# Banded graph adjacency with a runtime edge-reach test, and node degrees computed in column form

A Trainium2 kernel in raw Bass, reviewed for correctness before it was run.

## The reference

~~~python
import numpy as np
import jax
import jax.numpy as jnp
def _softmax(x, axis=-1):
    return jax.nn.softmax(x, axis=axis)
def _gelu(x):
    return jax.nn.gelu(x, approximate=True)
def _silu(x):
    return jax.nn.silu(x)
def _sigmoid(x):
    return jax.nn.sigmoid(x)
def _layernorm(x, axis=-1, eps=1e-05):
    m = jnp.mean(x, axis=axis, keepdims=True)
    v = jnp.var(x, axis=axis, keepdims=True)
    return (x - m) / jnp.sqrt(v + eps)
def _scatter_add(tgt, idx, src, axis=0):
    return tgt.at[idx].add(src)
def _segment_sum(src, seg, n):
    return jax.ops.segment_sum(src, seg, n)
kernel_name = 'mk_early_fusion_d1_tok_img256_r4_0eaefa'
def setup_inputs(seed: int=0):
    np.random.seed(seed)
    _w = jnp.asarray
    def _rec_inputs():
        import jax
        import jax.numpy as jnp
        _rk = jax.random.key(seed)
        x = 7.57192e-06 + 1.00007 * jax.random.normal(jax.random.fold_in(_rk, 1), (16, 3, 224, 224), jnp.float32)
        txt = 0.00191194 + 0.0219993 * jax.random.normal(jax.random.fold_in(_rk, 2), (16, 32, 64), jnp.float32)
        return (x, txt)
    x, txt = _rec_inputs()
    def _L0_tok_setup():
        import jax, jax.numpy as jnp
        import numpy as np
        import math
        GRID = 28
        NUM_PATCHES = GRID * GRID
        PATCH = 8
        IN_CH = 3
        HIDDEN = 64
        BATCH = 64
        def build_grid_edges():
            edges = []
            for i in range(GRID):
                for j in range(GRID):
                    cur = i * GRID + j
                    if j < GRID - 1:
                        edges.append([cur, cur + 1])
                    if i < GRID - 1:
                        edges.append([cur, cur + GRID])
            e = np.asarray(edges, dtype=np.int32).T
            e = np.concatenate([e, e[::-1]], axis=1)
            return jnp.asarray(e)
        def sin_positional_encoding(n, d):
            pos = jnp.arange(n, dtype=jnp.float32)[:, None]
            div = jnp.exp(jnp.arange(0, d, 2, dtype=jnp.float32) * (-math.log(10000.0) / d))
            pe = jnp.zeros((n, d), dtype=jnp.float32)
            pe = pe.at[:, 0::2].set(jnp.sin(pos * div))
            pe = pe.at[:, 1::2].set(jnp.cos(pos * div))
            return pe
        key = jax.random.key(seed)
        ks = jax.random.split(key, 8)
        s = 0.02
        return {'x': jax.random.normal(ks[0], (BATCH, IN_CH, 224, 224), dtype=jnp.float32), 'W_embed': jax.random.normal(ks[1], (IN_CH * PATCH * PATCH, HIDDEN), dtype=jnp.float32) * s, 'b_embed': jax.random.normal(ks[2], (HIDDEN,), dtype=jnp.float32) * s, 'W_gcn': jax.random.normal(ks[3], (3, HIDDEN, HIDDEN), dtype=jnp.float32) * s, 'b_gcn': jax.random.normal(ks[4], (3, HIDDEN), dtype=jnp.float32) * s, 'W_out': jax.random.normal(ks[5], (HIDDEN, 64), dtype=jnp.float32) * s, 'b_out': jax.random.normal(ks[6], (64,), dtype=jnp.float32) * s, 'edge_index': build_grid_edges()}
    _L0_tok_all = _L0_tok_setup()
    _L0_tok_in = {k: v for k, v in _L0_tok_all.items() if k in ('W_embed', 'b_embed', 'W_gcn', 'b_gcn', 'W_out', 'b_out', 'edge_index')}
    del _L0_tok_all
    def _L0_attn_setup():
        import jax, jax.numpy as jnp
        import numpy as np
        HEADS = 8
        DIM = 64
        DIM_HEAD = 64
        DH = DIM_HEAD // HEADS
        SCALE = DIM_HEAD ** (-0.5)
        LN_EPS = 1e-05
        key = jax.random.key(seed)
        k1, k2, k3 = jax.random.split(key, 3)
        b, n = (8, 2048)
        x = jax.random.normal(k1, (b, n, DIM), dtype=jnp.float32)
        Wqkv = jax.random.normal(k2, (DIM, 3 * DIM_HEAD), dtype=jnp.float32) * 0.02
        Wout = jax.random.normal(k3, (DIM_HEAD, DIM), dtype=jnp.float32) * 0.02
        bout = jnp.zeros((DIM,), dtype=jnp.float32)
        gamma = jnp.ones((DIM,), dtype=jnp.float32)
        beta = jnp.zeros((DIM,), dtype=jnp.float32)
        return {'x': x, 'Wqkv': Wqkv, 'Wout': Wout, 'bout': bout, 'gamma': gamma, 'beta': beta}
    _L0_attn_all = _L0_attn_setup()
    _L0_attn_in = {k: v for k, v in _L0_attn_all.items() if k in ('Wqkv', 'Wout', 'bout', 'gamma', 'beta')}
    del _L0_attn_all
    def _L0_ffn_setup():
        import jax, jax.numpy as jnp
        import numpy as np
        B, S, H, F, E, K = (8, 1024, 64, 128, 16, 2)
        EPS = 1e-05
        key = jax.random.key(seed)
        ks = jax.random.split(key, 9)
        sc = 0.02
        return {'x': jax.random.normal(ks[0], (B, S, H), dtype=jnp.float32), 'gate_w': jax.random.normal(ks[1], (H, E), dtype=jnp.float32) * sc, 'gate_b': jnp.zeros((E,), dtype=jnp.float32), 'w1': jax.random.normal(ks[2], (E, H, F), dtype=jnp.float32) * sc, 'b1': jnp.zeros((E, F), dtype=jnp.float32), 'w2': jax.random.normal(ks[3], (E, F, H), dtype=jnp.float32) * sc, 'b2': jnp.zeros((E, H), dtype=jnp.float32), 'gamma': jnp.ones((H,), dtype=jnp.float32), 'beta': jnp.zeros((H,), dtype=jnp.float32)}
    _L0_ffn_all = _L0_ffn_setup()
    _L0_ffn_in = {k: v for k, v in _L0_ffn_all.items() if k in ('gate_w', 'gate_b', 'w1', 'b1', 'w2', 'b2', 'gamma', 'beta')}
    del _L0_ffn_all
    return {'x': x, 'txt': txt, 'L0_tok_W_embed': _L0_tok_in['W_embed'], 'L0_tok_b_embed': _L0_tok_in['b_embed'], 'L0_tok_W_gcn': _L0_tok_in['W_gcn'], 'L0_tok_b_gcn': _L0_tok_in['b_gcn'], 'L0_tok_W_out': _L0_tok_in['W_out'], 'L0_tok_b_out': _L0_tok_in['b_out'], 'L0_tok_edge_index': _L0_tok_in['edge_index'], 'L0_attn_Wqkv': _L0_attn_in['Wqkv'], 'L0_attn_Wout': _L0_attn_in['Wout'], 'L0_attn_bout': _L0_attn_in['bout'], 'L0_attn_gamma': _L0_attn_in['gamma'], 'L0_attn_beta': _L0_attn_in['beta'], 'L0_ffn_gate_w': _L0_ffn_in['gate_w'], 'L0_ffn_gate_b': _L0_ffn_in['gate_b'], 'L0_ffn_w1': _L0_ffn_in['w1'], 'L0_ffn_b1': _L0_ffn_in['b1'], 'L0_ffn_w2': _L0_ffn_in['w2'], 'L0_ffn_b2': _L0_ffn_in['b2'], 'L0_ffn_gamma': _L0_ffn_in['gamma'], 'L0_ffn_beta': _L0_ffn_in['beta']}
def reference(x, txt, L0_tok_W_embed, L0_tok_b_embed, L0_tok_W_gcn, L0_tok_b_gcn, L0_tok_W_out, L0_tok_b_out, L0_tok_edge_index, L0_attn_Wqkv, L0_attn_Wout, L0_attn_bout, L0_attn_gamma, L0_attn_beta, L0_ffn_gate_w, L0_ffn_gate_b, L0_ffn_w1, L0_ffn_b1, L0_ffn_w2, L0_ffn_b2, L0_ffn_gamma, L0_ffn_beta):
    import jax
    import jax.numpy as jnp
    def _L0_tok_ref(x, W_embed, b_embed, W_gcn, b_gcn, W_out, b_out, edge_index):
        import jax, jax.numpy as jnp
        import numpy as np
        import math
        GRID = 28
        NUM_PATCHES = GRID * GRID
        PATCH = 8
        IN_CH = 3
        HIDDEN = 64
        BATCH = 64
        def build_grid_edges():
            edges = []
            for i in range(GRID):
                for j in range(GRID):
                    cur = i * GRID + j
                    if j < GRID - 1:
                        edges.append([cur, cur + 1])
                    if i < GRID - 1:
                        edges.append([cur, cur + GRID])
            e = np.asarray(edges, dtype=np.int32).T
            e = np.concatenate([e, e[::-1]], axis=1)
            return jnp.asarray(e)
        def sin_positional_encoding(n, d):
            pos = jnp.arange(n, dtype=jnp.float32)[:, None]
            div = jnp.exp(jnp.arange(0, d, 2, dtype=jnp.float32) * (-math.log(10000.0) / d))
            pe = jnp.zeros((n, d), dtype=jnp.float32)
            pe = pe.at[:, 0::2].set(jnp.sin(pos * div))
            pe = pe.at[:, 1::2].set(jnp.cos(pos * div))
            return pe
        B = x.shape[0]
        N = NUM_PATCHES
        p = x.reshape(B, IN_CH, GRID, PATCH, GRID, PATCH)
        p = p.transpose(0, 2, 4, 1, 3, 5).reshape(B, N, IN_CH * PATCH * PATCH)
        h = p @ W_embed + b_embed + sin_positional_encoding(N, HIDDEN)[None]
        src, dst = (edge_index[0], edge_index[1])
        deg = jnp.zeros((N,), dtype=h.dtype).at[dst].add(1.0) + 1.0
        dinv = deg ** (-0.5)
        enorm = (dinv[src] * dinv[dst])[None, :, None]
        snorm = (1.0 / deg)[None, :, None]
        for i in range(3):
            hw = h @ W_gcn[i]
            agg = hw * snorm
            agg = agg.at[:, dst].add(hw[:, src] * enorm)
            h = jax.nn.relu(agg + b_gcn[i])
        return h @ W_out + b_out
    def _L0_attn_ref(x, Wqkv, Wout, bout, gamma, beta):
        import jax, jax.numpy as jnp
        import numpy as np
        HEADS = 8
        DIM = 64
        DIM_HEAD = 64
        DH = DIM_HEAD // HEADS
        SCALE = DIM_HEAD ** (-0.5)
        LN_EPS = 1e-05
        b, n, c = x.shape
        qkv = x @ Wqkv
        qkv = qkv.reshape(b, n, 3, HEADS, DH).transpose(2, 0, 3, 1, 4)
        q, k, v = (qkv[0], qkv[1], qkv[2])
        k = jax.nn.softmax(k, axis=-2)
        q = q * SCALE
        A = jnp.einsum('bhid,bhie->bhde', k, q)
        out = jnp.einsum('bhjd,bhde->bhje', v, A)
        out = out.reshape(b, n, c)
        out = out @ Wout + bout
        mu = jnp.mean(out, axis=-1, keepdims=True)
        var = jnp.var(out, axis=-1, keepdims=True)
        out = (out - mu) * jax.lax.rsqrt(var + LN_EPS) * gamma + beta
        return out
    def _L0_ffn_ref(x, gate_w, gate_b, w1, b1, w2, b2, gamma, beta):
        import jax, jax.numpy as jnp
        import numpy as np
        B, S, H, F, E, K = (8, 1024, 64, 128, 16, 2)
        EPS = 1e-05
        gate_logits = x @ gate_w + gate_b
        topk_vals, topk_idx = jax.lax.top_k(gate_logits, K)
        topk_w = jax.nn.softmax(topk_vals, axis=-1)
        h = jax.nn.relu(jnp.einsum('bsh,ehf->bsef', x, w1) + b1)
        expert_out = jnp.einsum('bsef,efh->bseh', h, w2) + b2
        sel = jnp.take_along_axis(expert_out, topk_idx[:, :, :, None], axis=2)
        moe = jnp.sum(topk_w[..., None] * sel, axis=2)
        y = x + moe
        mu = jnp.mean(y, axis=-1, keepdims=True)
        var = jnp.var(y, axis=-1, keepdims=True)
        return (y - mu) / jnp.sqrt(var + EPS) * gamma + beta
    h = _L0_tok_ref(x, L0_tok_W_embed, L0_tok_b_embed, L0_tok_W_gcn, L0_tok_b_gcn, L0_tok_W_out, L0_tok_b_out, L0_tok_edge_index)
    h = jnp.concatenate([h, txt], axis=1)
    h = h + _L0_attn_ref(_layernorm(h, axis=-1), L0_attn_Wqkv, L0_attn_Wout, L0_attn_bout, L0_attn_gamma, L0_attn_beta)
    h = h + _L0_ffn_ref(_layernorm(h, axis=-1), L0_ffn_gate_w, L0_ffn_gate_b, L0_ffn_w1, L0_ffn_b1, L0_ffn_w2, L0_ffn_b2, L0_ffn_gamma, L0_ffn_beta)
    return h
_drawn_inputs = setup_inputs
def setup_inputs(seed=0):
    import zlib
    import numpy as np
    out = dict(_drawn_inputs(seed))
    spreads = {'L0_attn_bout': (0.0, 0.1),
     'L0_attn_gamma': (1.0, 0.2),
     'L0_attn_beta': (0.0, 0.442),
     'L0_ffn_gate_b': (0.0, 0.1),
     'L0_ffn_b1': (0.0, 0.8),
     'L0_ffn_b2': (0.0, 0.8),
     'L0_ffn_gamma': (1.0, 0.546),
     'L0_ffn_beta': (0.0, 0.554)}
    factors = {'x': 8.0,
     'txt': 8.0,
     'L0_tok_W_embed': 8.0,
     'L0_tok_b_embed': 8.0,
     'L0_tok_W_gcn': 8.0,
     'L0_tok_b_gcn': 6.748,
     'L0_tok_W_out': 8.0,
     'L0_attn_Wqkv': 4.914,
     'L0_attn_Wout': 3.849,
     'L0_ffn_w1': 7.538,
     'L0_ffn_w2': 5.092,
     'L0_tok_b_out': 8.0}
    for name, (base, spread) in spreads.items():
        noise = np.random.default_rng([zlib.crc32(name.encode()), seed]).standard_normal(out[name].shape)
        drawn = base * np.exp(spread * noise) if base else spread * noise
        out[name] = jnp.asarray(drawn.astype(out[name].dtype))
    for name, factor in factors.items():
        out[name] = (out[name] * factor).astype(out[name].dtype)
    return out
~~~

## The kernel before

This version passed the check below.

Parts that the change does not touch are left out, as marked.

~~~python
from contextlib import ExitStack
import math
import numpy as np
import concourse.bass as bass
from concourse import mybir
from concourse.alu_op_type import AluOpType as ALU
ACT = mybir.ActivationFunctionType
AX = mybir.AxisListType
F32 = mybir.dt.float32
F16 = mybir.dt.float16
BF16 = mybir.dt.bfloat16
I32 = mybir.dt.int32
GRID, PATCH, CH = 28, 8, 3
NODES = GRID * GRID
D = 64
TXT = 32
SEQ = NODES + TXT
IMAGES = 16
PAIRS = IMAGES // 2
HEADS, DH = 8, 8
TB = 112
NB = NODES // TB
TOK = SEQ // HEADS
NC = SEQ // TOK
LASTIMG = NODES - (NC - 1) * TOK
HALF = NODES // 2
RUN = PATCH // 2
KE = 2 * 2 * CH * PATCH
LAYERS = 3
EXPERTS, FF = 16, 128
GROUP = 4 * TOK
STEPS = 4 * EXPERTS
UNITS = STEPS // 2
EPS = 1e-5
SCALE = float(D) ** -0.5
TINY = 2.0 ** -60
HUGE = 3.0e38
def front_schedule():
    steps = []
    steps += [("embed", "pe", 0), ("embed", "pe", 1), ("embed_copy", "dve", 0)]
    for layer in range(LAYERS):
        steps.append(("node_mix", "pe", layer))
        steps.append(("node_copy", "dve", layer))
        steps.append(("aggregate", "pe", layer))
        steps.append(("graph_relu", "act", layer))
    steps += [("tokens", "pe", 0), ("tokens_copy", "dve", 0)]
    steps += [("ln_center", "dve", 0), ("ln_square", "act", 0), ("ln_var", "dve", 0), ("ln_rstd", "pool", 0),
              ("ln_apply", "dve", 0)]
    steps += [("x1_turn", "pe", 0), ("x1_copy", "act", 0), ("keys", "pe", 0), ("keys_max", "dve", 0),
              ("keys_exp", "act", 0), ("keys_turn", "pe", 0), ("keys_copy", "dve", 0), ("kx", "pe", 0),
# ... lines 51 to 53 left out
              ("attn_bias", "dve", 0)]
    steps += [("ln_center", "dve", 1), ("ln_square", "act", 1), ("ln_var", "dve", 1), ("ln_rstd", "pool", 1),
              ("ln_apply", "dve", 1), ("residual", "pool", 0)]
    steps += [("ln_center", "dve", 2), ("ln_square", "act", 2), ("ln_var", "dve", 2), ("ln_rstd", "pool", 2),
              ("ln_apply", "dve", 2)]
    steps += [("x2_split", "dve", 0), ("x2_turn", "pe", 0), ("x2_copy", "act", 0), ("logits", "pe", 0),
# ... lines 60 to 62 left out
def build(nc, x, txt, W_embed, b_embed, W_gcn, b_gcn, W_out, b_out, edges, Wqkv, Wout, bout, ga, ba,
          gate_w, gate_b, w1, b1, w2, b2, gf, bf, c_ident, c_iota, c_node, c_mask, c_pos, out):
    E = edges.shape[1]
    EP = 126
    EC = E // EP
    assert EP * EC == E
    with ExitStack() as ctx:
        def sb(name, shape, dt=F32):
            return ctx.enter_context(nc.sbuf_tensor(name, shape, dt))
        def sem(name):
            return ctx.enter_context(nc.semaphore(name))
        F = ctx.enter_context(nc.psum_tensor("front", [128, 4, 512], F32))
        Z = ctx.enter_context(nc.psum_tensor("hidden_ps", [128, 2, 512], F32))
        O = ctx.enter_context(nc.psum_tensor("expert_ps", [128, 2, 512], F32))
# ... lines 77 to 89 left out
        wvT = sb("wvT", [128, 128])
        watt = sb("watt", [128, 128])
        bg_rows = sb("bg_rows", [LAYERS, 2, D])
        bg = sb("bg", [128, LAYERS])
        btok = sb("btok", [TOK, D])
        batt = sb("batt", [TOK, D])
        ga_b = sb("ga_b", [TOK, D])
        ba_b = sb("ba_b", [TOK, D])
        gf_b = sb("gf_b", [TOK, D])
        bf_b = sb("bf_b", [TOK, D])
        gateb = sb("gateb", [TOK, EXPERTS])
        rev = sb("rev", [TOK, EXPERTS])
        mhalf = sb("mhalf", [128, NODES])
        gw = sb("gw", [128, EXPERTS])
        gwr = sb("gwr", [128, 2, EXPERTS])
        gw3 = sb("gw3", [128, 3, EXPERTS], BF16)
        w1max = sb("w1max", [FF, EXPERTS])
        w1pow = sb("w1pow", [FF, EXPERTS])
        w1inv = sb("w1inv", [FF, EXPERTS])
        w1s = sb("w1s", [128, 2, EXPERTS, FF], F16)
        b1n = sb("b1n", [EXPERTS, FF])
        b1s = sb("b1s", [FF, EXPERTS])
        w2s = sb("w2s", [FF, EXPERTS, D])
        b2d = sb("b2d", [128, NC, D])
        adj = sb("adj", [TB, NB, NODES])
        eidx = sb("eidx", [EP, 2, EC], I32)
        ef = sb("ef", [EP, 2, EC])
        shared = [[sb("shared_0", [128, EC * NODES]), 0], [sb("shared_1", [128, 10216]), 0]]
        alone = []
        def carve(area, shape, dt=F32):
            n = int(np.prod(shape[1:])) * (4 if dt == F32 else 2) // 4
            v = area[0][0:shape[0], area[1]:area[1] + n]
# ... lines 122 to 124 left out
            names = "abcde"[:len(shape) - 1]
            return v.rearrange(f"p ({' '.join(names)}) -> p {' '.join(names)}", **dict(zip(names, shape[1:])))
        def over(shape, dt=F32):
            n = int(np.prod(shape[1:])) * (4 if dt == F32 else 2) // 4
            for area in shared:
                if area[1] + n <= area[0].shape[1]:
                    return carve(area, shape, dt)
            alone.append(sb(f"alone_{len(alone)}", shape, dt))
            return alone[-1]
        hot = carve(shared[0], [EP, 2, EC, NODES], BF16)
        self_hot = carve(shared[1], [TB, NB, NODES], BF16)
        w1n = carve(shared[1], [D, EXPERTS, FF])
        w1sc = carve(shared[1], [FF, EXPERTS, D])
        w1T = carve(shared[1], [FF, 2, EXPERTS, 2, D], F16)
        deg = carve(shared[1], [TB, NODES])
        iota = carve(shared[1], [128, NODES])
        dinv = carve(shared[1], [TB, NODES])
        for area in shared:
            area[1] = 0
        ones = sb("ones", [128, 128], BF16)
        dsrc = sb("dsrc", [TB, NB])
        xt = sb("xt", [KE, GRID, GRID * PATCH])
        X = over([TB, NB, 2 * D])
        H = over([128, NODES])
        hL = sb("hL", [TOK, NC, 2, D])
        hb = over([TOK, NC, 2, D])
        xc = over([TOK, 2 * NC, D])
        sq = over([TOK, 2 * NC, D])
        st = sb("st", [TOK, LAYERS, 5, 2 * NC])
        x1 = over([TOK, NC, 2, D])
        x1T = over([128, NC, TOK])
        kneg = sb("kneg", [128, 1])
        ksum = sb("ksum", [128, 1])
        kinv = sb("kinv", [128, 1])
        ET = over([128, NC, TOK])
# ... lines 160 to 186 left out
        fin = over([TOK, 2, NC, D])
        s_const = sem("const_loaded")
        s_wz = sem("weights_zeroed")
        s_w = sem("weights_loaded")
        s_edge = sem("edges_loaded")
        s_wx = sem("expert_weights_loaded")
        s_ef = sem("edges_float")
        s_hot = sem("one_hots")
        s_oned = sem("ones_set")
        s_turn = sem("weights_turned")
        s_wcopy = sem("turned_copied")
        s_inv = sem("powers_inverted")
        s_posb = sem("pos_biased")
        s_w1t = sem("w1_turned")
        s_w1c = sem("w1_scaled")
        s_w1p = sem("w1_split_turned")
        s_w1s = sem("w1_ready")
        s_gw = sem("gate_weights_split")
        s_degs = sem("degree_sums")
        s_deg = sem("degrees")
        s_dinv = sem("degree_roots")
        s_dsrc = sem("source_roots")
        s_cnt = sem("edge_counts")
        s_adj = sem("adjacency")
        s_half = sem("exponent_set")
        counts = {
            "x_in": 192, "txt_in": 32, "embedded": 2, "embed": 2, "mixed": 6, "nodes": 6,
            "aggregated": 6, "graph": 6, "tokens_ps": 2, "tokens": 3, "stat": 9, "centred": 3, "squared": 3,
            "variance": 3, "rstd": 3, "normed": 3, "x1_turned": 2, "x1T_ready": 2, "keys_ps": 1, "kmax": 1,
            "kexp": 1, "keys_turned": 2, "keys_ready": 2, "kx_ps": 1, "kx_ready": 1, "kq_ps": 1, "kq_ready": 2,
            "vkq_ps": 1, "vkq_ready": 1, "heads_ps": 2, "heads_a": 1, "heads_b": 1, "heads_turned": 2,
            "zT_ready": 2, "attn_ps": 2, "attn": 2, "gam": 1, "hbeta": 1, "hres": 1, "x2_parts": 2, "x2_turned": 2, "x2T_ready": 2,
            "logits_ps": 2, "top2": 16, "top2b": 1, "top2_exp": 1, "gates": 4, "gates_turned": 1, "gates_ready": 1, "bias2_ps": 2,
            "base": 2,
            "hidden_ps": STEPS, "hidden": STEPS, "outputs_ps": UNITS, "gated": UNITS, "added": UNITS - 4,
            "folded": 4, "summed": 4, "f_stat": 6, "f_centred": 2, "f_squared": 2, "f_variance": 2, "f_rstd": 2,
            "f_normed": 2, "f_gamma": 2, "f_beta": 2, "final": 2, "stored": 32,
        }
        sems = {k: sem("s_" + k) for k in counts}
        def after(eng, name, p, k):
            v = p * counts[name] + k
# ... lines 228 to 240 left out
        def _(sp):
            def row_bc(dst, src, n):
                return sp.dma_start(dst[0:TOK, :], src.partition_broadcast(TOK))
            sp.dma_start(eidx[:], edges.rearrange("a (p j) -> p a j", j=EC)).then_inc(s_edge, 16)
            for d, s in ((iota, c_iota), (node, c_node), (ident, c_ident), (mask, c_mask), (pos, c_pos)):
                sp.dma_start(d[:], s).then_inc(s_const, 16)
# ... lines 247 to 302 left out
            sp.wait_ge(sems["stored"], 32 * PAIRS)
        def run(eng, name, front_step, ffn_step, ffn_end=None):
            steps = front_schedule()
            def body(front, par, ffn, fpar):
# ... lines 307 to 314 left out
            body(1, 1, 0, 0)
            with eng.Fori(0, (PAIRS - 2) // 2) as i:
                body(2 * i + 2, 0, 2 * i + 1, 1)
                body(2 * i + 3, 1, 2 * i + 2, 0)
            body(None, None, PAIRS - 1, 1)
        NW = 2 * 11 + 7
        @block.tensor
        def _(pe):
            mm, tr = pe.matmul, pe.transpose
            pe.wait_ge(s_const, 80)
            pe.wait_ge(s_w, 16 * NW)
            pe.wait_ge(s_wx, 16 * (3 + NC))
            tr(F[:, 0, 192:320], wv[:], ident[:])
            tr(F[:, 0, 320:336], b1n[:], ident[0:EXPERTS, 0:EXPERTS])
            tr(F[:, 0, 336:336 + LAYERS], bg_rows[:].rearrange("l b d -> l (b d)"), ident[0:LAYERS, 0:LAYERS]
               ).then_inc(s_turn, 1)
            for e in range(EXPERTS):
                t = tr(Z[:, e // 8, D * (e % 8):D * (e % 8 + 1)], w1n[:, e, :], ident[0:D, 0:D])
            t.then_inc(s_w1t, 1)
            pe.wait_ge(s_oned, 1)
            pe.wait_ge(s_hot, 2)
            pe.wait_ge(s_wcopy, 3)
            for h in range(2):
                for j in range(EC):
                    m = mm(F[0:TB, h, 0:HALF], ones[0:EP, 0:TB], hot[:, 1, j, HALF * h:HALF * (h + 1)],
                           start=(j == 0), stop=(j == EC - 1))
            m.then_inc(s_degs, 1)
            pe.wait_ge(s_hot, 3)
            for t in range(NB):
                for h in range(2):
                    q = 2 * t + h
                    bk = (q + 2) % 4
                    if q == 2:
                        pe.wait_ge(s_deg, 2)
                    if q >= 4:
                        pe.wait_ge(s_adj, q - 3)
                    for j in range(EC):
                        mm(F[0:TB, bk, 0:HALF], hot[:, 0, j, TB * t:TB * (t + 1)],
                           hot[:, 1, j, HALF * h:HALF * (h + 1)], start=(j == 0), stop=False)
                    mm(F[0:TB, bk, 0:HALF], self_hot[:, 0, 0:TB], self_hot[:, t, HALF * h:HALF * (h + 1)],
                       start=False, stop=True).then_inc(s_cnt, 1)
            pe.wait_ge(s_w1c, 6)
            for part in range(2):
                for e in range(EXPERTS):
                    dst = (O if part == 0 else Z)[:, e // 8, :].bitcast(F16)
                    t = tr(dst[:, FF * (e % 8):FF * (e % 8 + 1)], w1T[:, part, e].rearrange("f u k -> f (u k)"),
                           ident16[:])
                t.then_inc(s_w1p, 1)
            def front_step(what, idx, p, par):
                if what == "embed":
                    if idx == 0:
                        after(pe, "x_in", p, 192)
                        after(pe, "base", p, 0)
                        if isinstance(p, int) and p == 0:
                            pe.wait_ge(s_adj, 2 * NB)
                    v = xt[:].rearrange("p i (j w) -> p i j w", w=PATCH)
                    for w in range(RUN):
                        m = mm(F[:, 2 + idx, 0:HALF], wemb[:, w, :], v[:, 14 * idx:14 * idx + 14, :, w],
                               start=(w == 0), stop=(w == RUN - 1))
                    m.then_inc(sems["embedded"], 1)
                elif what == "node_mix":
                    if idx == 0:
                        after(pe, "embed", p, 2)
                    else:
                        after(pe, "graph", p, 2 * idx)
                    for t in range(NB):
                        m = mm(F[0:TB, t // 4, 128 * (t % 4):128 * (t % 4 + 1)], H[:, TB * t:TB * (t + 1)],
                               wg[:, idx, :], start=True, stop=True)
                        if t in (3, 6):
                            m.then_inc(sems["mixed"], 1)
                elif what == "aggregate":
                    after(pe, "nodes", p, 2 * idx + 2)
                    for h in range(2):
                        for t in range(NB):
                            m = mm(F[:, 2 + h, 0:HALF], X[:, t, :], adj[:, t, HALF * h:HALF * (h + 1)],
                                   start=(t == 0), stop=(t == NB - 1))
                        m.then_inc(sems["aggregated"], 1)
                elif what == "tokens":
                    after(pe, "graph", p, 6)
                    for c in range(NC):
                        n = TOK if c < NC - 1 else LASTIMG
                        m = mm(F[0:n, c // 4, 128 * (c % 4):128 * (c % 4 + 1)], H[:, TOK * c:TOK * c + n], wtok[:],
                               start=True, stop=True)
                        if c % 4 == 3:
                            m.then_inc(sems["tokens_ps"], 1)
                elif what == "x1_turn":
                    after(pe, "normed", p, 1)
                    for c in range(NC):
                        t = tr(F[:, 2 + c // 4, TOK * (c % 4):TOK * (c % 4 + 1)],
                               x1[:, c].rearrange("p b d -> p (b d)"), ident[0:TOK, 0:TOK])
                        if c % 4 == 3:
                            t.then_inc(sems["x1_turned"], 1)
# ... lines 407 to 425 left out
                elif what == "kq":
                    after(pe, "kx_ready", p, 1)
                    mm(F[:, 2, 0:128], kx[:], wq[:], start=True, stop=True).then_inc(sems["kq_ps"], 1)
                elif what == "vkq":
                    after(pe, "kq_ready", p, 2)
                    mm(F[:, 0, 0:128], wvT[:], kq[:], start=True, stop=True).then_inc(sems["vkq_ps"], 1)
                elif what == "heads":
                    after(pe, "vkq_ready", p, 1)
# ... lines 434 to 477 left out
                elif what == "bias2":
                    after(pe, "gates_ready", p, 1)
                    for b in range(2):
                        mm(F[0:TOK, 2 + b, :], gT[:, b, :], b2d[:].rearrange("p c d -> p (c d)"),
                           start=True, stop=True).then_inc(sems["bias2_ps"], 1)
            def hidden(p, par, n):
                g, e = divmod(n, EXPERTS)
# ... lines 485 to 512 left out
        def _(act):
# ... lines 514 to 516 left out
            act.copy(w1s[:, 1].rearrange("p (h e) f -> p h (e f)", h=2), Z[:].bitcast(F16)).then_inc(s_w1s, 1)
            act.wait_ge(s_wcopy, 3)
            def front_step(what, idx, p, par):
                if what == "graph_relu":
# ... lines 521 to 560 left out
                        after(act, "f_centred", p, b + 1)
                        act.activation(fsq[:], fxc[:], ACT.Square).then_inc(sems["f_squared"], 1)
            run(act, "act", front_step, ffn_step)
        @block.vector
        def _(dve):
            tt, ts, cp = dve.tensor_tensor, dve.tensor_scalar, dve.tensor_copy
            dve.wait_ge(s_edge, 16)
            cp(ef[:], eidx[:]).then_inc(s_ef, 1)
            dve.wait_ge(s_const, 80)
            cp(iota16[:], iota).then_inc(s_ef, 1)
            cp(ident16[:], ident[:]).then_inc(s_ef, 1)
            dve.wait_ge(s_ef, 3)
            for a in (1, 0):
                for j in range(EC):
                    m = ts(hot[:, a, j, :], iota16[0:EP, :], ef[:, a, j:j + 1], None, ALU.is_equal)
                m.then_inc(s_hot, 1)
            for t in range(NB):
                m = ts(self_hot[:, t, :], iota16[0:TB, :], node[:, t:t + 1], None, ALU.is_equal)
            m.then_inc(s_hot, 1)
            dve.wait_ge(s_turn, 1)
            cp(wvT[:], F[:, 0, 192:320]).then_inc(s_wcopy, 1)
            cp(bg[:], F[:, 0, 336:336 + LAYERS]).then_inc(s_wcopy, 1)
            ts(pos[:], pos[:], bemb[:], None, ALU.add).then_inc(s_posb, 1)
            dve.wait_ge(s_w1t, 1)
            for h in range(2):
                dve.tensor_reduce(w1max[:, 8 * h:8 * h + 8], Z[:, h, :].rearrange("p (e k) -> p e k", k=D), AX.X,
                                  ALU.max, apply_absolute_value=True).then_inc(s_w1c, 1)
            dve.wait_ge(s_w1c, 2)
            ts(w1max[:], w1max[:], TINY, None, ALU.max).then_inc(s_w1c, 1)
            dve.wait_ge(s_w1c, 3)
            ts(w1pow[:].bitcast(I32), w1max[:].bitcast(I32), 0x7F800000, None, ALU.bitwise_and).then_inc(s_w1c, 1)
            dve.wait_ge(s_w1c, 4)
            dve.reciprocal(w1inv[:], w1pow[:]).then_inc(s_inv, 1)
            dve.wait_ge(s_inv, 1)
            tt(b1s[:], F[:, 0, 320:336], w1inv[:], ALU.mult).then_inc(s_wcopy, 1)
            for h in range(2):
                m = tt(w1sc[:, 8 * h:8 * h + 8, :], Z[:, h, :].rearrange("p (e k) -> p e k", k=D),
                       bc(w1inv[:, 8 * h:8 * h + 8], D), ALU.mult)
            m.then_inc(s_w1c, 1)
            tt(w2s[:], w2s[:], bc(w1pow[:], D), ALU.mult)
            dve.wait_ge(s_w1c, 5)
            for u in range(2):
                m = cp(w1T[:, 0, :, u, :], w1sc[:])
            m.then_inc(s_gw, 1)
            dve.wait_ge(s_gw, 1)
            for u in range(2):
                m = tt(w1T[:, 1, :, u, :], w1sc[:], w1T[:, 0, :, u, :], ALU.subtract)
            m.then_inc(s_w1c, 1)
            cp(gw3[:, 0, :], gw[:]).then_inc(s_gw, 1)
            dve.wait_ge(s_gw, 2)
            tt(gwr[:, 0, :], gw[:], gw3[:, 0, :], ALU.subtract).then_inc(s_gw, 1)
            dve.wait_ge(s_gw, 3)
            cp(gw3[:, 1, :], gwr[:, 0, :]).then_inc(s_gw, 1)
            dve.wait_ge(s_gw, 4)
            tt(gwr[:, 1, :], gwr[:, 0, :], gw3[:, 1, :], ALU.subtract).then_inc(s_gw, 1)
            dve.wait_ge(s_gw, 5)
            cp(gw3[:, 2, :], gwr[:, 1, :]).then_inc(s_gw, 1)
            dve.wait_ge(s_degs, 1)
            for h in range(2):
                ts(deg[:, HALF * h:HALF * (h + 1)], F[0:TB, h, 0:HALF], 1.0, None, ALU.add).then_inc(s_deg, 1)
            dve.wait_ge(s_dinv, 1)
            for t in range(NB):
                m = tt(adj[:, 0, TB * t:TB * (t + 1)], dinv[:, TB * t:TB * (t + 1)], ident[0:TB, 0:TB], ALU.mult)
            m.then_inc(s_dsrc, 1)
            dve.wait_ge(s_dsrc, 1)
            dve.tensor_reduce(dsrc[:], adj[:, 0, :].rearrange("p (t n) -> p t n", n=TB), AX.X, ALU.add
                              ).then_inc(s_dsrc, 1)
            dve.wait_ge(s_dsrc, 2)
            for t in range(NB):
                for h in range(2):
                    q = 2 * t + h
                    dve.wait_ge(s_cnt, q + 1)
                    dve.scalar_tensor_tensor(adj[:, t, HALF * h:HALF * (h + 1)], F[0:TB, (q + 2) % 4, 0:HALF],
                                             dsrc[:, t:t + 1], dinv[:, HALF * h:HALF * (h + 1)], ALU.mult, ALU.mult
                                             ).then_inc(s_adj, 1)
            def ln_center(src, dst_c, stats, groups, p, k, pre):
                base_n = 3 * k
                dve.tensor_reduce(stats[:, 0, 0:groups], src, AX.X, ALU.add).then_inc(sems[pre + "stat"], 1)
                after(dve, pre + "stat", p, base_n + 1)
                ts(stats[:, 1, 0:groups], stats[:, 0, 0:groups], -1.0 / D, None, ALU.mult
                   ).then_inc(sems[pre + "stat"], 1)
                after(dve, pre + "stat", p, base_n + 2)
                tt(dst_c, src, bc(stats[:, 1, 0:groups], D), ALU.add).then_inc(sems[pre + "centred"], 1)
            def ln_var(sqv, stats, groups, p, k, pre):
                after(dve, pre + "squared", p, k + 1)
                dve.tensor_reduce(stats[:, 2, 0:groups], sqv, AX.X, ALU.add).then_inc(sems[pre + "stat"], 1)
                after(dve, pre + "stat", p, 3 * k + 3)
                ts(stats[:, 3, 0:groups], stats[:, 2, 0:groups], 1.0 / D, EPS, ALU.mult, ALU.add
                   ).then_inc(sems[pre + "variance"], 1)
            def front_step(what, idx, p, par):
                if what == "embed_copy":
                    for h in range(2):
# ... lines 653 to 657 left out
                        n = slice(HALF * h, HALF * (h + 1))
                        tt(H[:, n], F[:, 2 + h, 0:HALF], pos[:, n], ALU.add).then_inc(sems["embed"], 1)
                elif what == "node_copy":
                    for h, (t0, t1) in enumerate(((0, 4), (4, 7))):
# ... lines 662 to 666 left out
                elif what == "tokens_copy":
# ... lines 668 to 675 left out
                    tt(hL[0:LASTIMG, 7], F[0:LASTIMG, 1, 384:512].rearrange("p (c d) -> p c d", d=D),
                       bt[0:LASTIMG, 0:2], ALU.add).then_inc(sems["tokens"], 1)
                elif what == "ln_center":
                    if idx == 0:
# ... lines 680 to 690 left out
                elif what == "ln_apply":
# ... lines 692 to 694 left out
                    dst = (flat(x1[:]), flat(yn[:]), flat(x2[:, par]))[idx]
                    tt(dst, xc[:], bc(st[:, idx, 4], D), ALU.mult).then_inc(sems["normed"], 1)
                elif what == "keys_max":
                    after(dve, "keys_ps", p, 1)
# ... lines 699 to 705 left out
                elif what == "kx_copy":
                    after(dve, "kx_ps", p, 1)
                    cp(kx[:], F[:, 0, 0:128]).then_inc(sems["kx_ready"], 1)
                elif what == "kq_mask":
                    dve.reciprocal(kinv[:], ksum[:]).then_inc(sems["kq_ready"], 1)
# ... lines 711 to 714 left out
                elif what == "vkq_copy":
                    after(dve, "vkq_ps", p, 1)
                    cp(vkq[:], F[:, 0, 0:128]).then_inc(sems["vkq_ready"], 1)
                elif what == "heads_copy":
                    after(dve, "heads_ps", p, 1)
                    cp(zh[:, :, 0:4, :].rearrange("p h t e -> p t h e"),
                       F[0:TOK, 2, :].rearrange("p (t h e) -> p t h e", t=4, e=DH)).then_inc(sems["heads_a"], 1)
                elif what == "attn_bias":
                    for b in range(2):
                        after(dve, "attn_ps", p, b + 1)
                        tt(yL[:, :, b, :], F[0:TOK, 2 + b, :].rearrange("p (c d) -> p c d", d=D), rows(batt[:], NC),
                           ALU.add).then_inc(sems["attn"], 1)
                elif what == "x2_split":
                    after(dve, "normed", p, 3)
                    v = x2[:, par]
                    cp(x2s[:, :, :, 0, :], v).then_inc(sems["x2_parts"], 1)
                    after(dve, "x2_parts", p, 1)
                    tt(x2s[:, :, :, 1, :], v, x2s[:, :, :, 0, :], ALU.subtract).then_inc(sems["x2_parts"], 1)
                elif what == "top2_a":
                    for b in range(2):
                        after(dve, "logits_ps", p, b + 1)
                        dve.tensor_reduce(lg[:, NC * b:NC * (b + 1), :],
                                          F[0:TOK, 2 + b, 0:48 * NC].rearrange("p (c u e) -> p c e u", u=3, e=EXPERTS),
                                          AX.X, ALU.add).then_inc(sems["top2"], 1)
                    after(dve, "top2", p, 2)
                    tt(lg[:], lg[:], rows(gateb[:], 2 * NC), ALU.add).then_inc(sems["top2"], 1)
                    after(dve, "top2", p, 3)
                    top(lg, 0, p, 3)
                elif what == "top2_b":
                    dve.scalar_tensor_tensor(lg2[:], ohot[:, 0], -HUGE, lg[:], ALU.mult, ALU.add
                                             ).then_inc(sems["top2"], 1)
                    after(dve, "top2", p, 8)
                    dve.tensor_reduce(tv[:, 1], lg2[:], AX.X, ALU.max).then_inc(sems["top2"], 1)
                    after(dve, "top2", p, 9)
                    tt(tv[:, 4], tv[:, 1], tv[:, 0], ALU.subtract).then_inc(sems["top2"], 1)
                    tt(hit[:, 1], lg2[:], bc(tv[:, 1], EXPERTS), ALU.is_equal).then_inc(sems["top2"], 1)
                    after(dve, "top2", p, 11)
                    tt(hit[:, 1], hit[:, 1], rows(rev[:], 2 * NC), ALU.mult).then_inc(sems["top2"], 1)
                    after(dve, "top2", p, 12)
                    dve.tensor_reduce(tv[:, 3], hit[:, 1], AX.X, ALU.max).then_inc(sems["top2"], 1)
                    after(dve, "top2", p, 13)
                    tt(ohot[:, 1], hit[:, 1], bc(tv[:, 3], EXPERTS), ALU.is_equal).then_inc(sems["top2"], 1)
                elif what == "top2_c":
                    after(dve, "top2_exp", p, 1)
                    ts(tv[:, 6], tv[:, 5], 1.0, None, ALU.add).then_inc(sems["top2"], 1)
                    after(dve, "top2", p, 15)
                    dve.reciprocal(tv[:, 7], tv[:, 6]).then_inc(sems["top2"], 1)
                    after(dve, "top2", p, 16)
                    tt(tv[:, 8], tv[:, 5], tv[:, 7], ALU.mult).then_inc(sems["gates"], 1)
                    tt(hit[:, 0], ohot[:, 0], bc(tv[:, 7], EXPERTS), ALU.mult).then_inc(sems["gates"], 1)
                    after(dve, "gates", p, 2)
                    tt(hit[:, 1], ohot[:, 1], bc(tv[:, 8], EXPERTS), ALU.mult).then_inc(sems["gates"], 1)
                    after(dve, "gates", p, 3)
                    tt(gate[:, par], hit[:, 0], hit[:, 1], ALU.add).then_inc(sems["gates"], 1)
                elif what == "gates_copy":
                    after(dve, "gates_turned", p, 1)
                    cp(gT[:].rearrange("p b t -> p (b t)"), F[:, 0, 0:2 * TOK]).then_inc(sems["gates_ready"], 1)
                elif what == "base":
                    for b in range(2):
                        after(dve, "bias2_ps", p, b + 1)
                        tt(base[:, par, b], x2[:, par, :, b, :], F[0:TOK, 2 + b, :].rearrange("p (c d) -> p c d", d=D),
                           ALU.add).then_inc(sems["base"], 1)
            def top(src, k, p, n0):
                dve.tensor_reduce(tv[:, k], src[:], AX.X, ALU.max).then_inc(sems["top2"], 1)
                after(dve, "top2", p, n0 + 1)
                tt(hit[:, k], src[:], bc(tv[:, k], EXPERTS), ALU.is_equal).then_inc(sems["top2"], 1)
                after(dve, "top2", p, n0 + 2)
                tt(hit[:, k], hit[:, k], rows(rev[:], 2 * NC), ALU.mult).then_inc(sems["top2"], 1)
                after(dve, "top2", p, n0 + 3)
                dve.tensor_reduce(tv[:, 2 + k], hit[:, k], AX.X, ALU.max).then_inc(sems["top2b"], 1)
                after(dve, "top2b", p, 1)
                tt(ohot[:, k], hit[:, k], bc(tv[:, 2 + k], EXPERTS), ALU.is_equal).then_inc(sems["top2"], 1)
                after(dve, "top2", p, n0 + 4)
            def ffn_step(p, par, n):
                if n < STEPS and n % 2 == 1:
# ... lines 790 to 798 left out
                    else:
                        after(dve, "added", p, 7 * g + ep - 2 if ep >= 3 else 7 * g)
                        dst = tmp[:, ep % 2].rearrange("p (c e d) -> p c e d", c=4, e=2)
                    tt(dst, src, gv, ALU.mult).then_inc(sems["gated"], 1)
                for b in range(2):
                    at = 35 if b == 0 else STEPS
                    if n == at:
                        after(dve, "summed", p, 2 * b + 2)
                        ln_center(ys[:], fxc[:], fst, NC, p, b, "f_")
                        ln_var(fsq[:], fst, NC, p, b, "f_")
                        after(dve, "f_rstd", p, b + 1)
                        tt(fxc[:], fxc[:], bc(fst[:, 4, 0:NC], D), ALU.mult).then_inc(sems["f_normed"], 1)
            run(dve, "dve", front_step, ffn_step)
        @block.gpsimd
        def _(pool):
            tt = pool.tensor_tensor
            for w in (wemb, wg, wtok, wk, wq, wv, watt, b2d):
                m = pool.memset(w[:], 0.0)
            m.then_inc(s_wz, 1)
            pool.memset(ones[:], 1.0).then_inc(s_oned, 1)
            pool.memset(mhalf[:], -0.5).then_inc(s_half, 1)
            for e in range(EXPERTS):
                m = pool.memset(rev[:, e:e + 1], float(EXPERTS - e))
            m.then_inc(s_half, 1)
            pool.wait_ge(s_half, 2)
            pool.wait_ge(s_deg, 2)
            tt(dinv[:], deg[:], mhalf[0:TB, :], ALU.pow).then_inc(s_dinv, 1)
            pool.wait_ge(s_w, 16 * NW)
            def front_step(what, idx, p, par):
                if what == "ln_rstd":
                    after(pool, "variance", p, idx + 1)
                    tt(st[:, idx, 4], st[:, idx, 3], mhalf[0:TOK, 0:2 * NC], ALU.pow).then_inc(sems["rstd"], 1)
                    if idx == 0:
                        after(pool, "hres", p, 0)
                        tt(flat(hb[:]), flat(hL[:]), rows(ba_b[:], 2 * NC), ALU.add).then_inc(sems["hbeta"], 1)
                elif what == "residual":
                    after(pool, "normed", p, 2)
                    tt(flat(yn[:]), flat(yn[:]), rows(ga_b[:], 2 * NC), ALU.mult).then_inc(sems["gam"], 1)
                    after(pool, "gam", p, 1)
                    after(pool, "hbeta", p, 1)
                    after(pool, "final", p - 2, 2)
                    tt(flat(hres[:, par]), flat(yn[:]), flat(hb[:]), ALU.add).then_inc(sems["hres"], 1)
            def ffn_step(p, par, n):
                if n < STEPS and n % 2 == 1:
                    u = n // 2
                    g, ep = divmod(u, 8)
                    if ep:
                        a = acc[:, g % 2].rearrange("p c e d -> p (c e d)")
                        after(pool, "gated", p, u + 1)
                        after(pool, "added", p, 7 * g + ep - 1)
                        tt(a, a, tmp[:, ep % 2], ALU.add).then_inc(sems["added"], 1)
                    if ep == 7:
                        b, h = g // 2, g % 2
# ... lines 852 to 854 left out
                        dst = ys[:, 4 * h:4 * h + 4, :]
                        tt(dst, acc[:, g % 2, :, 0, :], acc[:, g % 2, :, 1, :], ALU.add).then_inc(sems["folded"], 1)
                        after(pool, "folded", p, g + 1)
                        tt(dst, dst, base[:, par, b, 4 * h:4 * h + 4, :], ALU.add).then_inc(sems["summed"], 1)
                for b in range(2):
                    at = 36 if b == 0 else STEPS
                    if n == at:
                        after(pool, "f_variance", p, b + 1)
                        tt(fst[:, 4, 0:NC], fst[:, 3, 0:NC], mhalf[0:TOK, 0:NC], ALU.pow).then_inc(sems["f_rstd"], 1)
                        after(pool, "f_normed", p, b + 1)
                        tt(fxc[:], fxc[:], rows(gf_b[:], NC), ALU.mult).then_inc(sems["f_gamma"], 1)
                        after(pool, "f_gamma", p, b + 1)
                        tt(fxc[:], fxc[:], rows(bf_b[:], NC), ALU.add).then_inc(sems["f_beta"], 1)
                        after(pool, "f_beta", p, b + 1)
                        after(pool, "stored", p - 1, 32)
                        tt(fin[:, b], fxc[:], hres[:, par, :, b, :], ALU.add).then_inc(sems["final"], 1)
            run(pool, "pool", front_step, ffn_step)
def constants():
# ... lines 873 to 885 left out
_INS = ["x", "txt", "L0_tok_W_embed", "L0_tok_b_embed", "L0_tok_W_gcn", "L0_tok_b_gcn", "L0_tok_W_out",
# ... lines 887 to 889 left out
def kernel(**inputs):
# ... lines 891 to 894 left out
    for name in _INS:
        a = np.ascontiguousarray(inputs[name])
        arrays["in_" + name] = a
        args.append(nc.dram_tensor("in_" + name, a.shape, mybir.dt.from_np(a.dtype), kind="ExternalInput").ap())
    for name, a in constants().items():
        arrays["const_" + name] = a
        args.append(nc.dram_tensor("const_" + name, a.shape, mybir.dt.from_np(a.dtype), kind="ExternalInput").ap())
    out = nc.dram_tensor("out_0", (IMAGES, SEQ, D), F32, kind="ExternalOutput").ap()
# ... lines 903 to 906 left out
~~~

## The change

Each grid edge joins nodes at most `REACH` = 28 apart, so a tile of 112 source nodes only reaches targets in a window of at most 168 columns. The edge counts, the weighting and the three aggregations per pair are cut to those windows. The largest edge distance is measured on the chip, and a register branch keeps the full-width path for any other edge list. Degrees are summed as one column per tile, rooted once in a [112, 7] tile, and spread over all partitions by a ones-by-diagonal matmul, which replaces a power over [112, 784].

~~~diff
--- before.py
+++ after.py
@@ -30,12 +30,15 @@
 EXPERTS, FF = 16, 128
 GROUP = 4 * TOK
 STEPS = 4 * EXPERTS
 UNITS = STEPS // 2
+REACH = GRID
 EPS = 1e-5
 SCALE = float(D) ** -0.5
 TINY = 2.0 ** -60
 HUGE = 3.0e38
+def window(t):
+    return max(0, TB * t - REACH), min(NODES, TB * (t + 1) + REACH)
 def front_schedule():
     steps = []
     steps += [("embed", "pe", 0), ("embed", "pe", 1), ("embed_copy", "dve", 0)]
     for layer in range(LAYERS):
@@ -98,9 +101,9 @@
         gf_b = sb("gf_b", [TOK, D])
         bf_b = sb("bf_b", [TOK, D])
         gateb = sb("gateb", [TOK, EXPERTS])
         rev = sb("rev", [TOK, EXPERTS])
-        mhalf = sb("mhalf", [128, NODES])
+        mhalf = sb("mhalf", [128, 2 * NC])
         gw = sb("gw", [128, EXPERTS])
         gwr = sb("gwr", [128, 2, EXPERTS])
         gw3 = sb("gw3", [128, 3, EXPERTS], BF16)
         w1max = sb("w1max", [FF, EXPERTS])
@@ -135,14 +138,19 @@
         self_hot = carve(shared[1], [TB, NB, NODES], BF16)
         w1n = carve(shared[1], [D, EXPERTS, FF])
         w1sc = carve(shared[1], [FF, EXPERTS, D])
         w1T = carve(shared[1], [FF, 2, EXPERTS, 2, D], F16)
-        deg = carve(shared[1], [TB, NODES])
+        ddiag = carve(shared[1], [TB, NB, TB])
         iota = carve(shared[1], [128, NODES])
         dinv = carve(shared[1], [TB, NODES])
         for area in shared:
             area[1] = 0
-        ones = sb("ones", [128, 128], BF16)
+        one16 = sb("one16", [128, 1], BF16)
+        ones = sb("ones", [TB, TB])
+        reach = sb("reach", [EP, EC + 1])
+        far_max = sb("far_max", [1, 1])
+        far = sb("far", [1, 1], I32)
+        degc = sb("degc", [TB, NB])
         dsrc = sb("dsrc", [TB, NB])
         xt = sb("xt", [KE, GRID, GRID * PATCH])
         X = over([TB, NB, 2 * D])
         H = over([128, NODES])
@@ -203,10 +211,15 @@
         s_w1s = sem("w1_ready")
         s_gw = sem("gate_weights_split")
         s_degs = sem("degree_sums")
         s_deg = sem("degrees")
-        s_dinv = sem("degree_roots")
         s_dsrc = sem("source_roots")
+        s_ddiag = sem("roots_on_diagonals")
+        s_dinv_ps = sem("roots_spread")
+        s_dinv = sem("target_roots")
+        s_reach = sem("edge_reach")
+        s_reachT = sem("edge_reach_turned")
+        s_far = sem("far_edges_known")
         s_cnt = sem("edge_counts")
         s_adj = sem("adjacency")
         s_half = sem("exponent_set")
         counts = {
@@ -330,30 +343,41 @@
                ).then_inc(s_turn, 1)
             for e in range(EXPERTS):
                 t = tr(Z[:, e // 8, D * (e % 8):D * (e % 8 + 1)], w1n[:, e, :], ident[0:D, 0:D])
             t.then_inc(s_w1t, 1)
-            pe.wait_ge(s_oned, 1)
+            pe.wait_ge(s_reach, 2)
+            tr(F[0:1, 1, 0:EP], reach[:, EC:EC + 1], ident[0:EP, 0:EP]).then_inc(s_reachT, 1)
+            pe.wait_ge(s_oned, 2)
             pe.wait_ge(s_hot, 2)
-            pe.wait_ge(s_wcopy, 3)
-            for h in range(2):
+            for t in range(NB):
                 for j in range(EC):
-                    m = mm(F[0:TB, h, 0:HALF], ones[0:EP, 0:TB], hot[:, 1, j, HALF * h:HALF * (h + 1)],
+                    m = mm(F[0:TB, 2, t:t + 1], hot[:, 1, j, TB * t:TB * (t + 1)], one16[0:EP, :],
                            start=(j == 0), stop=(j == EC - 1))
             m.then_inc(s_degs, 1)
+            pe.wait_ge(s_ddiag, 1)
+            pe.wait_ge(s_wcopy, 3)
+            pe.wait_ge(s_far, 1)
+            for t in range(NB):
+                h, o = t // 4, TB * (t % 4)
+                m = mm(F[0:TB, h, o:o + TB], ones[:], ddiag[:, t, :], start=True, stop=True)
+            m.then_inc(s_dinv_ps, 1)
+            far_pe = pe.value_load(far[0:1, 0:1], min_val=0, max_val=1)
             pe.wait_ge(s_hot, 3)
-            for t in range(NB):
-                for h in range(2):
-                    q = 2 * t + h
-                    bk = (q + 2) % 4
-                    if q == 2:
-                        pe.wait_ge(s_deg, 2)
-                    if q >= 4:
-                        pe.wait_ge(s_adj, q - 3)
-                    for j in range(EC):
-                        mm(F[0:TB, bk, 0:HALF], hot[:, 0, j, TB * t:TB * (t + 1)],
-                           hot[:, 1, j, HALF * h:HALF * (h + 1)], start=(j == 0), stop=False)
-                    mm(F[0:TB, bk, 0:HALF], self_hot[:, 0, 0:TB], self_hot[:, t, HALF * h:HALF * (h + 1)],
-                       start=False, stop=True).then_inc(s_cnt, 1)
+            pe.wait_ge(s_dinv, 2)
+            def count(q, t, n0, n1, inc):
+                if q >= 4:
+                    pe.wait_ge(s_adj, inc * (q - 3))
+                for j in range(EC):
+                    mm(F[0:TB, q % 4, 0:n1 - n0], hot[:, 0, j, TB * t:TB * (t + 1)], hot[:, 1, j, n0:n1],
+                       start=(j == 0), stop=False)
+                mm(F[0:TB, q % 4, 0:n1 - n0], self_hot[:, 0, 0:TB], self_hot[:, t, n0:n1], start=False, stop=True
+                   ).then_inc(s_cnt, inc)
+            with pe.If(far_pe):
+                for q in range(2 * NB):
+                    count(q, q // 2, HALF * (q % 2), HALF * (q % 2 + 1), 1)
+            with pe.Else():
+                for t in range(NB):
+                    count(t, t, *window(t), 2)
             pe.wait_ge(s_w1c, 6)
             for part in range(2):
                 for e in range(EXPERTS):
                     dst = (O if part == 0 else Z)[:, e // 8, :].bitcast(F16)
@@ -383,13 +407,22 @@
                         if t in (3, 6):
                             m.then_inc(sems["mixed"], 1)
                 elif what == "aggregate":
                     after(pe, "nodes", p, 2 * idx + 2)
-                    for h in range(2):
-                        for t in range(NB):
-                            m = mm(F[:, 2 + h, 0:HALF], X[:, t, :], adj[:, t, HALF * h:HALF * (h + 1)],
-                                   start=(t == 0), stop=(t == NB - 1))
-                        m.then_inc(sems["aggregated"], 1)
+                    with pe.If(far_pe):
+                        for h in range(2):
+                            for t in range(NB):
+                                m = mm(F[:, 2 + h, 0:HALF], X[:, t, :], adj[:, t, HALF * h:HALF * (h + 1)],
+                                       start=(t == 0), stop=(t == NB - 1))
+                            m.then_inc(sems["aggregated"], 1)
+                    with pe.Else():
+                        for h in range(2):
+                            near = [t for t in range(NB) if window(t)[0] < HALF * (h + 1) and window(t)[1] > HALF * h]
+                            for t in near:
+                                n0, n1 = max(window(t)[0], HALF * h), min(window(t)[1], HALF * (h + 1))
+                                m = mm(F[:, 2 + h, n0 - HALF * h:n1 - HALF * h], X[:, t, :], adj[:, t, n0:n1],
+                                       start=(t == near[0]), stop=(t == near[-1]), skip_group_check=True)
+                            m.then_inc(sems["aggregated"], 1)
                 elif what == "tokens":
                     after(pe, "graph", p, 6)
                     for c in range(NC):
                         n = TOK if c < NC - 1 else LASTIMG
@@ -569,15 +602,23 @@
             dve.wait_ge(s_const, 80)
             cp(iota16[:], iota).then_inc(s_ef, 1)
             cp(ident16[:], ident[:]).then_inc(s_ef, 1)
             dve.wait_ge(s_ef, 3)
+            tt(reach[:, 0:EC], ef[:, 0, :], ef[:, 1, :], ALU.subtract).then_inc(s_reach, 1)
+            dve.wait_ge(s_reach, 1)
+            dve.tensor_reduce(reach[:, EC:EC + 1], reach[:, 0:EC], AX.X, ALU.max, apply_absolute_value=True
+                              ).then_inc(s_reach, 1)
             for a in (1, 0):
                 for j in range(EC):
                     m = ts(hot[:, a, j, :], iota16[0:EP, :], ef[:, a, j:j + 1], None, ALU.is_equal)
                 m.then_inc(s_hot, 1)
             for t in range(NB):
                 m = ts(self_hot[:, t, :], iota16[0:TB, :], node[:, t:t + 1], None, ALU.is_equal)
             m.then_inc(s_hot, 1)
+            dve.wait_ge(s_reachT, 1)
+            dve.tensor_reduce(far_max[:], F[0:1, 1, 0:EP], AX.X, ALU.max).then_inc(s_reach, 1)
+            dve.wait_ge(s_reach, 3)
+            ts(far[:], far_max[:], float(REACH), None, ALU.is_gt).then_inc(s_far, 1)
             dve.wait_ge(s_turn, 1)
             cp(wvT[:], F[:, 0, 192:320]).then_inc(s_wcopy, 1)
             cp(bg[:], F[:, 0, 336:336 + LAYERS]).then_inc(s_wcopy, 1)
             ts(pos[:], pos[:], bemb[:], None, ALU.add).then_inc(s_posb, 1)
@@ -615,25 +656,28 @@
             tt(gwr[:, 1, :], gwr[:, 0, :], gw3[:, 1, :], ALU.subtract).then_inc(s_gw, 1)
             dve.wait_ge(s_gw, 5)
             cp(gw3[:, 2, :], gwr[:, 1, :]).then_inc(s_gw, 1)
             dve.wait_ge(s_degs, 1)
-            for h in range(2):
-                ts(deg[:, HALF * h:HALF * (h + 1)], F[0:TB, h, 0:HALF], 1.0, None, ALU.add).then_inc(s_deg, 1)
-            dve.wait_ge(s_dinv, 1)
+            ts(degc[:], F[0:TB, 2, 0:NB], 1.0, None, ALU.add).then_inc(s_deg, 1)
+            dve.wait_ge(s_dsrc, 1)
             for t in range(NB):
-                m = tt(adj[:, 0, TB * t:TB * (t + 1)], dinv[:, TB * t:TB * (t + 1)], ident[0:TB, 0:TB], ALU.mult)
-            m.then_inc(s_dsrc, 1)
-            dve.wait_ge(s_dsrc, 1)
-            dve.tensor_reduce(dsrc[:], adj[:, 0, :].rearrange("p (t n) -> p t n", n=TB), AX.X, ALU.add
-                              ).then_inc(s_dsrc, 1)
-            dve.wait_ge(s_dsrc, 2)
-            for t in range(NB):
-                for h in range(2):
-                    q = 2 * t + h
-                    dve.wait_ge(s_cnt, q + 1)
-                    dve.scalar_tensor_tensor(adj[:, t, HALF * h:HALF * (h + 1)], F[0:TB, (q + 2) % 4, 0:HALF],
-                                             dsrc[:, t:t + 1], dinv[:, HALF * h:HALF * (h + 1)], ALU.mult, ALU.mult
-                                             ).then_inc(s_adj, 1)
+                m = ts(ddiag[:, t, :], ident[0:TB, 0:TB], dsrc[:, t:t + 1], None, ALU.mult)
+            m.then_inc(s_ddiag, 1)
+            dve.wait_ge(s_dinv_ps, 1)
+            cp(dinv[:, 0:4 * TB], F[0:TB, 0, 0:4 * TB]).then_inc(s_dinv, 1)
+            cp(dinv[:, 4 * TB:], F[0:TB, 1, 0:3 * TB]).then_inc(s_dinv, 1)
+            far_dve = dve.value_load(far[0:1, 0:1], min_val=0, max_val=1)
+            dve.wait_ge(s_dinv, 2)
+            def weigh(q, t, n0, n1, inc):
+                dve.wait_ge(s_cnt, inc * (q + 1))
+                dve.scalar_tensor_tensor(adj[:, t, n0:n1], F[0:TB, q % 4, 0:n1 - n0], dsrc[:, t:t + 1],
+                                         dinv[:, n0:n1], ALU.mult, ALU.mult).then_inc(s_adj, inc)
+            with dve.If(far_dve):
+                for q in range(2 * NB):
+                    weigh(q, q // 2, HALF * (q % 2), HALF * (q % 2 + 1), 1)
+            with dve.Else():
+                for t in range(NB):
+                    weigh(t, t, *window(t), 2)
             def ln_center(src, dst_c, stats, groups, p, k, pre):
                 base_n = 3 * k
                 dve.tensor_reduce(stats[:, 0, 0:groups], src, AX.X, ALU.add).then_inc(sems[pre + "stat"], 1)
                 after(dve, pre + "stat", p, base_n + 1)
@@ -814,16 +858,17 @@
             tt = pool.tensor_tensor
             for w in (wemb, wg, wtok, wk, wq, wv, watt, b2d):
                 m = pool.memset(w[:], 0.0)
             m.then_inc(s_wz, 1)
+            pool.memset(one16[:], 1.0).then_inc(s_oned, 1)
             pool.memset(ones[:], 1.0).then_inc(s_oned, 1)
             pool.memset(mhalf[:], -0.5).then_inc(s_half, 1)
             for e in range(EXPERTS):
                 m = pool.memset(rev[:, e:e + 1], float(EXPERTS - e))
             m.then_inc(s_half, 1)
             pool.wait_ge(s_half, 2)
-            pool.wait_ge(s_deg, 2)
-            tt(dinv[:], deg[:], mhalf[0:TB, :], ALU.pow).then_inc(s_dinv, 1)
+            pool.wait_ge(s_deg, 1)
+            tt(dsrc[:], degc[:], mhalf[0:TB, 0:NB], ALU.pow).then_inc(s_dsrc, 1)
             pool.wait_ge(s_w, 16 * NW)
             def front_step(what, idx, p, par):
                 if what == "ln_rstd":
                     after(pool, "variance", p, idx + 1)
~~~

## The check

The check is the build for the chip, then a run in the instruction-level simulator with its race detector on. The run must end, and the outputs must be finite and agree with the reference within bounds. The ways it can end:

A. it passes
B. a data race: two accesses to the same memory (SBUF, PSUM or DRAM) that nothing orders, a PSUM bank conflict among them
C. a semaphore race: a wait that different increments can meet, or an increment or clear that is not ordered with a wait and can change what the wait sees
D. deadlock or hang: instructions wait on each other for ever, whether the build finds the cycle, the simulator stops, or the run times out
E. NaN or inf turns up in an output or on the way
F. wrong values: finite, but they differ from the reference by more than the check allows
G. a read of memory that was never written or still holds another tile's data, or an access out of bounds
H. the build refuses the kernel: no space, an operand or instruction that the hardware rules do not allow, or a check of the builder such as low-precision accumulation
I. the chip stops the program with an error

## The review, before the run

**Written bits in the windowed aggregate.** For `h` = 0 the windows are 0–140, 84–252, 196–364 and 308–392. For `h` = 1 they are 392–476, 420–588, 532–700 and 644–784. Both halves are covered without gaps.

Only `near[0]` has `start`. By the Trainium skill's PSUM page, it clears the bits of the whole 2 KiB bank on the quadrants written, here all four. Later matmuls then overwrite fresh columns and add on the 56-column overlaps. Old data from earlier uses of banks 2 and 3 is therefore not added in. `skip_group_check=True` covers the irregular group. This is sound, provided the simulator clears by bank.

**Unwritten parts of `adj`.** `weigh(t, t, *window(t), 2)` fills exactly `window(t)`, and the aggregate's `n0, n1` stay inside it. Both engines branch on the same `far`. The largest grid distance is 28, and `is_gt` 28 gives 0, so the near path runs.

**Reading `far`.** PE waits on `s_far` before its `value_load`. DVE has no direct wait on its own write. The order still follows: `far` → `s_far` → PE's spread matmuls → `s_dinv_ps` → DVE's wait → `dve.value_load`.

**PSUM banks in setup.**
- Bank 0: `wvT`, `bg` and `b1s` are read before `s_wcopy` 3, and PE waits for 3 before the spread.
- Bank 1: the turned reach is reduced before `s_reach` 3 and then `s_far`, and PE waits on `s_far`.
- Bank 2: the degree columns are read into `degc`. `s_deg` → Pool → `s_dsrc` → `s_ddiag` orders that read before any later write to bank 2.
- Banks 0 and 1 again: the two `dinv` copies finish at `s_dinv` 2, which PE waits for before `count`.
- In `count`, q = 4 reuses bank 0 after `s_adj` ≥ 2 (near) or ≥ 1 (far). Either value means that weigh 0 is done.

**Semaphore totals.** Near is 7 × 2 = 14 and far is 14 × 1 = 14 for both `s_cnt` and `s_adj`. The embed step's `s_adj` ≥ `2 * NB` = 14 holds on both paths. `aggregated` gains 2 per layer in either branch, so 6 per pair is unchanged. `s_oned` reaches 2, `s_dinv` 2 and `s_reach` 3, each from one engine. The third `s_reach` increment comes only after PE has passed its wait for 2.

**Deadlock.** DVE's new wait on `s_reachT` needs PE's weights and `s_reach` 2. Both one-hot halves and `self_hot` are issued before it, and the old wait on `s_turn` came at the same place. The degree chain DVE → Pool → DVE → PE → DVE has no cycle.

**Same-engine dependencies.** `reach`, `far_max` and `dinv` each have a wait between writer and reader. `dsrc` and `degc` cross engines with waits.

**Memory.** `ddiag` takes 784 words, the same as the old `deg`, so `shared[1]` still ends at 10216. `mhalf` shrinks to 16 columns, and its users need 7, 8 and 16. The overlaid buffers are first written after `embedded`, which follows `s_adj` 14 and PE's last setup reads.

**Shapes.** The reach transpose is [126,1] → [1,126] with a 126-square identity. The degree matmul is [126,112]ᵀ·[126,1]. `dinv[:, 4 * TB:]` is 336 columns, matching `3 * TB`. No new VectorE instruction takes two PSUM inputs.

**Numerics.** The spread adds one value to zeros. The windowed sum drops only zero terms, so the gates see nearly the same numbers as before.

**Least trust: builder rules.** `then_inc(s_cnt, inc)` and `then_inc(s_adj, inc)` use 2 on compute instructions, while the Trainium skill's front page says that compute semaphores go up by 1. No other visible compute instruction here does this. `pe.If(far_pe)` on a bare loaded value, `pe.Else()` and `value_load` on PE and DVE are also new here. `one16` occupies 2 bytes per partition, so the fp32 `ones` after it depends on the allocator aligning. None of these is shown to be refused, and the arithmetic is right if each is accepted as written.

A 0.70, B 0.04, C 0.03, D 0.04, E 0.02, F 0.04, G 0.02, H 0.10, I 0.01

Forecast: A

## The result

The version passed the check.

## Which parts matter

Each of these was run through the same check:

- the change without its part at lines 334 to 391 (from `pe.wait_ge(s_oned, 1)`) of the kernel before: was refused by the build ("IndexError: slice (Some(0), Some(126), None) for dimension 0 is out of range [0, 112] for [112, 112] /   line 928, in kernel: build(nc, *args, out) /   line 334, in build: @block.tensor")

## Why

The version passes, so the race detector found no unordered access on the path that ran, and the numbers agree within the check's bounds. The slips named are worked out from the code and are not run.

**Accumulation over windows.** In each half only the first tile carries `start=(t == near[0])`. By the Trainium skill's PSUM page, that clears the written-bits of the whole bank on the quadrants written, and a later matmul overwrites where the bit is clear and adds where it is set. The windows 0–140, 84–252, 196–364 and 308–392 cover half 0. The windows 392–476, 420–588, 532–700 and 644–784 cover half 1. Inside a half, neighbours overlap by 56 columns, and those must add. A `start` on every window would have cleared the bits between neighbours and lost the first partial sum there.

**Degree columns.** Seven groups share bank 2, and each begins with a clearing matmul. They are safe because the `t` loop finishes one group before it opens the next, and a clear leaves data in place. Swapping the `t` and `j` loops would have broken the sums.

**Parts of `adj` never written.** `weigh(t, t, *window(t), 2)` fills `window(t)`, and on the near path the aggregate reads only `max(window(t)[0], HALF * h)` to `min(window(t)[1], HALF * (h + 1))`. Both engines branch on one word, `far`. A full-width read after a windowed write would have met memory that was never written.

**The branch word.** DVE writes `far` and raises `s_far`. PE waits with `pe.wait_ge(s_far, 1)` before the spread matmuls and before its own load. DVE loads it after `dve.wait_ge(s_dinv_ps, 1)`, which PE raises only later, so DVE's write is complete by then.

**Banks in setup.** PE waits with `pe.wait_ge(s_wcopy, 3)` and `pe.wait_ge(s_far, 1)` before it reuses banks 0 and 1 for the spread. It then waits with `pe.wait_ge(s_dinv, 2)` before counts land there. Without that last wait, a count could write bank 0 while DVE copies `dinv` out of it.

**Totals.** Seven near steps at 2 and fourteen far steps at 1 both give 14, which `pe.wait_ge(s_adj, 2 * NB)` needs. An increment of 1 on the near path would stop at 7, and that wait would never end.

**The run with a part left out.** Keeping the old PE text of lines 334 to 391, the setup and the old aggregate, is refused by the build: dimension 0 is sliced to 126 where the tensor has 112. The old degree matmul reads `ones[0:EP, 0:TB]`, and `ones` is now `sb("ones", [TB, TB])`. The PE part and the new declarations therefore belong together. That run ended before simulation and says nothing about ordering.

**Not settled.** By the code, grid edges give a reach of 28, `is_gt` gives 0, and the near path runs. The pass alone would look the same had both engines taken the far path, which is also meant to be correct. An edge list with a longer edge was not run. The gain in time and bitwise equality with the version before are not shown.

## On a chip

The rule that the review quotes is that compute semaphores go up by 1, while `then_inc(s_cnt, inc)` and `then_inc(s_adj, inc)` use 2 on the near path; the build and simulator accept this, but no chip run is shown. How `value_load` and a branch on PE and DVE behave on silicon is likewise not shown.

## The review in hindsight

The forecast was right. Three steps decided it. The windows were listed with numbers and set against the bank-wide clear by `near[0]`. The range written into `adj` was matched with the range read. Both branches were summed to 14 for `s_cnt` and `s_adj`. The indirect order of DVE's load of `far` through `s_dinv_ps` was also traced rather than assumed.

The builder rules it trusted least, an increment of 2 on compute instructions among them, were accepted by the build and the simulator. Its caution about the increment was fair, since a rule in the text spoke against it.

There are two small gaps. For bank 2 it checked when the degree columns are read, but not that seven groups with their own `start` share the bank. That is safe because the groups use separate columns and run one after another. And "the gates see nearly the same numbers as before" was stated without working out the fp32 spread; the pass supports agreement within bounds, not more.

## What to carry to other kernels

When accumulation moves from full width to overlapping windows, list the windows with numbers, check that the first matmul clears the bank's bits on every quadrant the later ones write and that none clears them again while those sums are open, and check that every range read was written. When a branch changes the number of steps, add up each semaphore on both paths against the waits that follow. When a shared constant changes shape, look for every old user: here the old PE code against the new `ones` was refused by the build.
